# Placement of the first-layernorm square sums in the Scalar engine's unit loop of the language-model tower kernel

A Trainium2 kernel in raw Bass, reviewed for correctness before it was run.

## The reference

~~~python
import numpy as np
import jax
import jax.numpy as jnp
def _softmax(x, axis=-1):
    return jax.nn.softmax(x, axis=axis)
def _gelu(x):
    return jax.nn.gelu(x, approximate=True)
def _silu(x):
    return jax.nn.silu(x)
def _sigmoid(x):
    return jax.nn.sigmoid(x)
def _layernorm(x, axis=-1, eps=1e-05):
    m = jnp.mean(x, axis=axis, keepdims=True)
    v = jnp.var(x, axis=axis, keepdims=True)
    return (x - m) / jnp.sqrt(v + eps)
def _scatter_add(tgt, idx, src, axis=0):
    return tgt.at[idx].add(src)
def _segment_sum(src, seg, n):
    return jax.ops.segment_sum(src, seg, n)
kernel_name = 'mk_lm_tower_d1_tok_ids1024_r4_3a0e3d'
def setup_inputs(seed: int=0):
    np.random.seed(seed)
    _w = jnp.asarray
    def _rec_inputs():
        import jax
        import jax.numpy as jnp
        _rk = jax.random.key(seed)
        x = jax.random.randint(jax.random.fold_in(_rk, 1), (32, 512), 0, 267694, jnp.int32)
        return x
    x = _rec_inputs()
    def _L0_tok_setup():
        import jax, jax.numpy as jnp
        import numpy as np
        N_TOKEN = 267735
        CUTOFF_ENDS = [0, 5000, 10000, 50000, 267735]
        D_PROJ = 256
        DIV_VAL = 4
        EMB_SCALE = D_PROJ ** 0.5
        key = jax.random.key(seed)
        ks = jax.random.split(key, 9)
        inp = jax.random.randint(ks[0], (4, 512), 0, N_TOKEN, dtype=jnp.int64)
        d = {'inp': inp}
        for i in range(4):
            l, r = (CUTOFF_ENDS[i], CUTOFF_ENDS[i + 1])
            d_emb_i = 256 // DIV_VAL ** i
            d[f'emb{i}'] = jax.random.normal(ks[1 + i], (r - l, d_emb_i), dtype=jnp.float32) * 0.02
            d[f'proj{i}'] = jax.random.normal(ks[5 + i], (D_PROJ, d_emb_i), dtype=jnp.float32) * 0.02
        return d
    _L0_tok_all = _L0_tok_setup()
    _L0_tok_in = {k: v for k, v in _L0_tok_all.items() if k in ('emb0', 'emb1', 'emb2', 'emb3', 'proj0', 'proj1', 'proj2', 'proj3')}
    del _L0_tok_all
    def _L0_attn_setup():
        import jax, jax.numpy as jnp
        import numpy as np
        B, N, C = (8, 1024, 256)
        key = jax.random.key(seed)
        k1, k2, k3 = jax.random.split(key, 3)
        x = jax.random.normal(k1, (B, N, C), dtype=jnp.float32)
        w_qkv = jax.random.normal(k2, (3 * C, C), dtype=jnp.float32) * C ** (-0.5)
        w_conv1 = jax.random.normal(k3, (C,), dtype=jnp.float32) * C ** (-0.5)
        return {'x': x, 'w_qkv': w_qkv, 'w_conv1': w_conv1}
    _L0_attn_all = _L0_attn_setup()
    _L0_attn_in = {k: v for k, v in _L0_attn_all.items() if k in ('w_qkv', 'w_conv1')}
    del _L0_attn_all
    def _L0_ffn_setup():
        import jax, jax.numpy as jnp
        import numpy as np
        BLOCK_SIZE = 32
        FP6_E2M3_MAX = 7.5
        def _build_fp6_e2m3_grid():
            vals = set()
            for bits in range(64):
                s = bits >> 5 & 1
                e = bits >> 3 & 3
                m = bits & 7
                v = m / 8.0 if e == 0 else (1.0 + m / 8.0) * 2.0 ** (e - 1)
                vals.add(-v if s else v)
            return np.array(sorted(vals), dtype=np.float32)
        _GRID = jnp.asarray(_build_fp6_e2m3_grid())
        def _nearest_on_grid(x, grid):
            idx = jnp.clip(jnp.searchsorted(grid, x), 0, grid.shape[0] - 1)
            idx_lo = jnp.maximum(idx - 1, 0)
            v_hi = grid[idx]
            v_lo = grid[idx_lo]
            return jnp.where(jnp.abs(x - v_lo) <= jnp.abs(x - v_hi), v_lo, v_hi)
        def _mx_quantize(t, eps=1e-30):
            rows, K = t.shape
            blocks = t.reshape(rows, K // BLOCK_SIZE, BLOCK_SIZE)
            scales = jnp.maximum(jnp.max(jnp.abs(blocks), axis=-1) / FP6_E2M3_MAX, eps)
            q = _nearest_on_grid(blocks / scales[..., None], _GRID)
            return (q, scales)
        key = jax.random.key(seed)
        k1, k2, k3 = jax.random.split(key, 3)
        x = jax.random.normal(k1, (8, 2048, 256), dtype=jnp.float32)
        weight = jax.random.normal(k2, (256, 256), dtype=jnp.float32) * 0.02
        bias = jax.random.normal(k3, (256,), dtype=jnp.float32) * 0.02
        return {'x': x, 'weight': weight, 'bias': bias}
    _L0_ffn_all = _L0_ffn_setup()
    _L0_ffn_in = {k: v for k, v in _L0_ffn_all.items() if k in ('weight', 'bias')}
    del _L0_ffn_all
    return {'x': x, 'L0_tok_emb0': _L0_tok_in['emb0'], 'L0_tok_emb1': _L0_tok_in['emb1'], 'L0_tok_emb2': _L0_tok_in['emb2'], 'L0_tok_emb3': _L0_tok_in['emb3'], 'L0_tok_proj0': _L0_tok_in['proj0'], 'L0_tok_proj1': _L0_tok_in['proj1'], 'L0_tok_proj2': _L0_tok_in['proj2'], 'L0_tok_proj3': _L0_tok_in['proj3'], 'L0_attn_w_qkv': _L0_attn_in['w_qkv'], 'L0_attn_w_conv1': _L0_attn_in['w_conv1'], 'L0_ffn_weight': _L0_ffn_in['weight'], 'L0_ffn_bias': _L0_ffn_in['bias']}
def reference(x, L0_tok_emb0, L0_tok_emb1, L0_tok_emb2, L0_tok_emb3, L0_tok_proj0, L0_tok_proj1, L0_tok_proj2, L0_tok_proj3, L0_attn_w_qkv, L0_attn_w_conv1, L0_ffn_weight, L0_ffn_bias):
    import jax
    import jax.numpy as jnp
    def _L0_tok_ref(inp, emb0, emb1, emb2, emb3, proj0, proj1, proj2, proj3):
        import jax, jax.numpy as jnp
        import numpy as np
        N_TOKEN = 267735
        CUTOFF_ENDS = [0, 5000, 10000, 50000, 267735]
        D_PROJ = 256
        DIV_VAL = 4
        EMB_SCALE = D_PROJ ** 0.5
        embs = (emb0, emb1, emb2, emb3)
        projs = (proj0, proj1, proj2, proj3)
        flat = inp.reshape(-1)
        out = jnp.zeros((flat.shape[0], D_PROJ), dtype=emb0.dtype)
        for i in range(4):
            l, r = (CUTOFF_ENDS[i], CUTOFF_ENDS[i + 1])
            mask = (flat >= l) & (flat < r)
            idx = jnp.clip(flat - l, 0, embs[i].shape[0] - 1)
            e_i = embs[i][idx]
            e_i = jnpp_proj = jnp.einsum('nd,pd->np', e_i, projs[i])
            out = out + jnp.where(mask[:, None], e_i, jnp.zeros((), dtype=e_i.dtype))
        out = out.reshape(inp.shape + (D_PROJ,)) * jnp.asarray(EMB_SCALE, dtype=out.dtype)
        return out
    def _L0_attn_ref(x, w_qkv, w_conv1):
        import jax, jax.numpy as jnp
        import numpy as np
        B, N, C = (8, 1024, 256)
        b, n, c = x.shape
        scale = c ** (-0.5)
        qkv = jnp.einsum('bnc,dc->bnd', x, w_qkv)
        q = qkv[..., :c]
        k = qkv[..., c:2 * c]
        v = qkv[..., 2 * c:]
        agent = jnp.einsum('bnc,c->bn', q, w_conv1)
        agent_attn = jax.nn.softmax(jnp.einsum('bn,bnc->bc', agent * scale, k), axis=-1)
        agent_v = jax.nn.softmax(jnp.einsum('bc,bnc->bn', agent_attn, v), axis=-1)
        agent_v = jnp.einsum('bn,bnc->bc', agent_v, v)
        agent_tok = jax.nn.softmax(agent[:, :, None], axis=-1)
        return agent_tok * agent_v[:, None, :]
    def _L0_ffn_ref(x, weight, bias):
        import jax, jax.numpy as jnp
        import numpy as np
        BLOCK_SIZE = 32
        FP6_E2M3_MAX = 7.5
        def _build_fp6_e2m3_grid():
            vals = set()
            for bits in range(64):
                s = bits >> 5 & 1
                e = bits >> 3 & 3
                m = bits & 7
                v = m / 8.0 if e == 0 else (1.0 + m / 8.0) * 2.0 ** (e - 1)
                vals.add(-v if s else v)
            return np.array(sorted(vals), dtype=np.float32)
        _GRID = jnp.asarray(_build_fp6_e2m3_grid())
        def _nearest_on_grid(x, grid):
            idx = jnp.clip(jnp.searchsorted(grid, x), 0, grid.shape[0] - 1)
            idx_lo = jnp.maximum(idx - 1, 0)
            v_hi = grid[idx]
            v_lo = grid[idx_lo]
            return jnp.where(jnp.abs(x - v_lo) <= jnp.abs(x - v_hi), v_lo, v_hi)
        def _mx_quantize(t, eps=1e-30):
            rows, K = t.shape
            blocks = t.reshape(rows, K // BLOCK_SIZE, BLOCK_SIZE)
            scales = jnp.maximum(jnp.max(jnp.abs(blocks), axis=-1) / FP6_E2M3_MAX, eps)
            q = _nearest_on_grid(blocks / scales[..., None], _GRID)
            return (q, scales)
        batch_shape = x.shape[:-1]
        in_features = x.shape[-1]
        x2 = x.astype(jnp.float32).reshape(-1, in_features)
        w2 = weight.astype(jnp.float32)
        xq, xs = _mx_quantize(x2)
        wq, ws = _mx_quantize(w2)
        xd = (xq * xs[..., None]).reshape(x2.shape)
        wd = (wq * ws[..., None]).reshape(w2.shape)
        out = xd @ wd.T + bias
        return out.reshape(*batch_shape, -1)
    h = _L0_tok_ref(x, L0_tok_emb0, L0_tok_emb1, L0_tok_emb2, L0_tok_emb3, L0_tok_proj0, L0_tok_proj1, L0_tok_proj2, L0_tok_proj3)
    h = h + _L0_attn_ref(_layernorm(h, axis=-1), L0_attn_w_qkv, L0_attn_w_conv1)
    h = h + _L0_ffn_ref(_layernorm(h, axis=-1), L0_ffn_weight, L0_ffn_bias)
    return h
_drawn_inputs = setup_inputs
def setup_inputs(seed=0):
    import zlib
    import numpy as np
    out = dict(_drawn_inputs(seed))
    spreads = {}
    factors = {}
    for name, (base, spread) in spreads.items():
        noise = np.random.default_rng([zlib.crc32(name.encode()), seed]).standard_normal(out[name].shape)
        drawn = base * np.exp(spread * noise) if base else spread * noise
        out[name] = jnp.asarray(drawn.astype(out[name].dtype))
    for name, factor in factors.items():
        out[name] = (out[name] * factor).astype(out[name].dtype)
    return out
~~~

## The kernel before

This version passed the check below.

Parts that the change does not touch are left out, as marked.

~~~python
import numpy as np
import concourse.bass as bass
from concourse import mybir
from contextlib import ExitStack
F32 = mybir.dt.float32
BF16 = mybir.dt.bfloat16
FP8 = mybir.dt.float8e4
I32 = mybir.dt.int32
ALU = mybir.AluOpType
ACT = mybir.ActivationFunctionType
AX = mybir.AxisListType.X
P = 128
D = 256
EXT = D + 2
BATCHES, SEQ = 32, 512
TB = SEQ // P
TILES = BATCHES * TB
GB = 8
GT = GB * TB
GROUPS = BATCHES // GB
UB = 2
UNITS = BATCHES // UB
UG = GB // UB
OCT = 8
OCTETS = TILES // OCT
OG = GT // OCT
EMB_LEAD, SQ_LEAD = 8, 6
CUTS = (0, 5000, 10000, 50000, 267735)
HEAD = CUTS[2]
W2, W3 = 16, 4
SLOTS = W2 // W3
NARROW = W2 + W3
STACK = 6 * NARROW
ROWS3 = -(-(CUTS[4] - CUTS[3]) // SLOTS)
SLABS, SLAB, SM, SP_ = 10, 500, 4, 125
EMB_SCALE = 16.0
ATTN_SCALE = 1.0 / 16.0
LN_EPS = 1e-5
FP6_MAX = 7.5
Q_EPS = 1e-30
BLK = 32
NBLK = D // BLK
CT = 32
TO8 = 1.0 / 64.0
RSQRT_SEED = 0x5F3759DF
FROM = 2
def lm_tower(nc, tok, narrow, emb0, emb1, proj0, proj1, proj32, proj0T, proj1T, proj32T,
             w_qkv, w_conv1, ffn_w, ffn_b, out):
    head = nc.dram_tensor("head_rows", (HEAD, EXT), F32, kind="Internal").ap()
    with ExitStack() as ctx:
        def sb(name, shape, dt=F32):
            return ctx.enter_context(nc.sbuf_tensor(name, shape, dt))
        def sem(name):
            return ctx.enter_context(nc.semaphore(name))
        bank = [ctx.enter_context(nc.psum_tensor(f"bank{i}", [P, 512], F32)) for i in range(8)]
# ... lines 56 to 168 left out
        W_LOADS, SMALL_LOADS = 11, 6 + 3
# ... lines 170 to 218 left out
        def _(pool):
# ... lines 220 to 252 left out
            gather_blocks(2 * OG + 2)
            for o in range(2 * OG, OCTETS):
                gather_heads(o)
                if o + 3 < OCTETS:
                    gather_blocks(o + 3)
        @block.vector
        def _(dve):
# ... lines 260 to 318 left out
            STEPS_O = 7
# ... lines 320 to 475 left out
            STATS_U = 16
            def unit_stats(u, between):
                dve.wait_ge(sq2_done[0], UB * TB // 2 * (u + 1))
                dve.wait_ge(sq2_done[1], UB * TB // 2 * (u + 1))
                if u:
                    dve.wait_ge(xd_ready[0], u)
                    dve.wait_ge(xd_ready[1], u)
                dve.wait_ge(stat_step, stat(v.tensor_scalar(var2[:], ssq2[:], 1.0 / D, LN_EPS, ALU.mult, ALU.add)))
                rsqrt(rstd2[:], var2[:], nseed2[:], nt2[:], between)
                r2 = rstd2[:].unsqueeze(2).to_broadcast([P, UB * TB, NBLK])
                dve.wait_ge(amax_done, UB * (u + 1))
                at = stat(v.tensor_tensor(qs[:], amax[:], r2, ALU.mult))
                between(11)
                dve.wait_ge(stat_step, at)
                at = stat(v.tensor_scalar(qs[:], qs[:], 1.0 / FP6_MAX, Q_EPS, ALU.mult, ALU.max))
                between(12)
                dve.wait_ge(stat_step, at)
                at = stat(v.reciprocal(qk[:], qs[:]))
                between(13)
                dve.wait_ge(stat_step, at)
                v.tensor_scalar(qs[:], qs[:], 1.0 / TO8, None, ALU.mult)
                at = stat(v.tensor_tensor(qk[:], qk[:], r2, ALU.mult))
                between(14)
                dve.wait_ge(stat_step, at)
                at = stat(v.tensor_scalar(qk[:], qk[:], TO8, None, ALU.mult))
                between(15)
                dve.wait_ge(stat_step, at)
            def quantise(b):
                par = b % 2
                n = slice(b % UB * TB, (b % UB + 1) * TB)
                qb = q8[:, par].rearrange("p t (b c) -> p (t b) c", c=BLK)
                if b >= 2:
                    dve.wait_ge(xdT_pe, UB * (b - 1))
                v.tensor_tensor(qb, cen[:, b // UB % 2, n, :].rearrange("p t (b c) -> p (t b) c", c=BLK),
                                qk[:, n, :].rearrange("p t b -> p (t b)").unsqueeze(2)
                                .to_broadcast([P, TB * NBLK, BLK]), ALU.mult,
                                saturate=False).then_inc(q8_ready, 1)
                dve.wait_ge(q8_ready, b + 1)
                v.tensor_tensor(xd[:, par].rearrange("p t (b c) -> p (t b) c", c=BLK), qb,
                                qs[:, n, :].rearrange("p t b -> p (t b)").unsqueeze(2)
                                .to_broadcast([P, TB * NBLK, BLK]), ALU.mult).then_inc(xd_ready[par], 1)
            def add_out(b, pr):
                rows = h[:, b * TB + 2 * pr:b * TB + 2 * pr + 2, 0:D]
                dve.wait_ge(out_pe[pr], b + 1)
                v.tensor_tensor(rows, bank[5 + pr][:].rearrange("p (t c) -> p t c", t=2), rows,
                                ALU.add).then_inc(out_sum[pr], 1)
            def nothing(n):
                pass
            row_stats(0, nothing)
            copy_y(0)
            copy_yT(0)
            z_max(0)
            attn_of(0)
            copy_aT(0)
            copy_u(0)
            for r in range(GT):
                u_product(0, r)
                if r == GT // 2:
                    expand_octet(OG + 3)
            t_max(0)
            coef_r(0)
            expand_octet(EMB_LEAD)
            copy_r(0)
            copy_rT(0)
            copy_av(0)
            for k in range(UNITS + 2):
                g, s = k // UG, k % UG
                front, back, ahead, octet = k < UNITS, 1 <= k <= UNITS, g + 1 < GROUPS, k + EMB_LEAD + 1
                rows_early = front and s in (1, 2)
                def fill(n):
                    if n < STEPS_O and octet < OCTETS:
                        expand_step(octet, n)
                    if rows_early and 0 <= n - STEPS_O < TB:
                        add_av(UB * k, n - STEPS_O)
                    if s == 3 and ahead:
                        u_product(g + 1, 2 * n)
                        u_product(g + 1, 2 * n + 1)
                if back:
                    unit_stats(k - 1, fill)
                else:
                    for n in range(STATS_U):
                        fill(n)
                if s == 2 and ahead:
                    copy_yT(g + 1)
                if back and front and s == 0:
                    copy_rT(g)
                if back:
                    quantise(UB * (k - 1))
                if s == 2 and ahead:
                    z_max(g + 1)
                if s == 3 and ahead:
                    t_max(g + 1)
                if back and front and s == 0:
                    copy_av(g)
                if k >= 2:
                    for pr in range(2):
                        add_out(UB * (k - 1) - 1, pr)
                if s == 2 and ahead:
                    attn_of(g + 1)
                if front:
                    if not rows_early:
                        for i in range(TB):
                            add_av(UB * k, i)
                    if s == 1 and ahead:
                        row_stats(g + 1, lambda n: add_av(UB * k + 1, n) if n < TB else None)
                    else:
                        for i in range(TB):
                            add_av(UB * k + 1, i)
                    if s == 2 and ahead:
                        copy_aT(g + 1)
                    if s == 3 and ahead:
                        coef_r(g + 1)
                    block_max(UB * k)
                if back:
                    quantise(UB * (k - 1) + 1)
                if s == 2 and ahead:
                    copy_u(g + 1)
                if back:
                    for pr in range(2):
                        add_out(UB * (k - 1), pr)
                if s == 1 and ahead:
                    copy_y(g + 1)
                if s == 3 and ahead:
                    copy_r(g + 1)
                if front:
                    block_max(UB * k + 1)
        @block.scalar
        def _(act):
            s = nc.scalar
            act.sem_inc(h_sb, FROM)
            def copy_partsT(o):
                act.wait_ge(pT_pe, o + 1 + FROM)
                s.copy(partsT[:], bank[0][0:STACK, :].bitcast(BF16)).then_inc(pT_sb, 1)
            def copy_h(o, tiles):
                for i in tiles:
                    act.wait_ge(h_pe, OCT * o + i + 1)
                    s.copy(h[:, bass.ds(o * OCT + i, 1), :].rearrange("p a c -> p (a c)"),
                           bank[1 - i % 2][:, 0:EXT]).then_inc(h_sb, 1)
            def square_octet(o):
                act.wait_ge(head_in, 16 * OCT * (o + 1))
                for t in range(OCT * o, OCT * (o + 1)):
                    if t >= 2:
                        act.wait_ge(sq1_done[t % 2], t // 2)
                    s.activation(junk_sq1[:, t % 2, :], h[:, t, 0:D], ACT.Square, bias=h[:, t, D + 1:EXT],
                                 accum_out=ssq1[:, t:t + 1]).then_inc(sq1_done[t % 2], 1)
            def channel_exp(g):
                act.wait_ge(tokd_ready, g + 1)
                s.activation(toke[:], tokd[:], ACT.Exp).then_inc(toke_ready, 1)
                act.wait_ge(zmax_ready, g + 1)
                s.activation(attn_e[:], bank[7][0:GB, 0:D], ACT.Exp, bias=zmax[:],
                             accum_out=zsum[:]).then_inc(zexp_ready, 1)
            def token_exp(g):
                act.wait_ge(tmax_ready, g + 1)
                s.activation(p_e[:], bank[7][0:GB, :], ACT.Exp, bias=tmax[:],
                             accum_out=tsum[:]).then_inc(texp_ready, 1)
            def centre(b):
                if b >= 2 * UB:
                    act.wait_ge(q8_ready, b - 2 * UB + 1)
                act.wait_ge(h_added[b % 2], b // 2 + 1)
                for i in range(TB):
                    t = b * TB + i
                    last = s.activation(cen[:, b // UB % 2, b % UB * TB + i, :], h[:, t, 0:D], ACT.Identity,
                                        bias=h[:, t, D + 1:EXT])
                last.then_inc(cen_ready, 1)
            def square_batch(b):
                act.wait_ge(cen_ready, b + 1)
                if b >= UB:
                    act.wait_ge(q8_ready, b // UB * UB - 1)
                for i in range(TB):
                    n, at = b * TB + i, b % UB * TB + i
                    if n >= 2:
                        act.wait_ge(sq2_done[n % 2], n // 2)
                    s.activation(junk_sq2[:, n % 2, :], cen[:, b // UB % 2, at, :], ACT.Square,
                                 accum_out=ssq2[:, at:at + 1]).then_inc(sq2_done[n % 2], 1)
            def copy_xdT(pair):
                b, pr = pair // 2, pair % 2
                if b:
                    act.wait_ge(out_pe[pr], b)
                act.wait_ge(xdT_pe, pair + 1)
                s.copy(xdT[:, pr, :], bank[4][:]).then_inc(xdT_sb, 1)
            with act.Fori(0, OG) as o:
                copy_partsT(o)
                copy_h(o, range(OCT))
            for n in range(2):
                copy_partsT(OG + n)
                copy_h(OG + n, range(OCT))
                square_octet(2 * n)
                square_octet(2 * n + 1)
            channel_exp(0)
            copy_partsT(OG + 2)
            copy_h(OG + 2, range(OCT))
            token_exp(0)
            copy_partsT(OG + 3)
            copy_h(OG + 3, range(OCT))
            for k in range(UNITS + 1):
                g, sl = k // UG, k % UG
                front, back, ahead, octet, pair = k < UNITS, k >= 1, g + 1 < GROUPS, k + EMB_LEAD, 2 * UB * (k - 1)
                if octet < OCTETS:
                    copy_partsT(octet)
                    copy_h(octet, range(OCT))
                if k and k + SQ_LEAD < OCTETS:
                    square_octet(k + SQ_LEAD)
                early = front and sl in (1, 2)
                if early:
                    centre(UB * k)
                if back:
                    copy_xdT(pair)
                if sl == 2 and ahead:
                    channel_exp(g + 1)
                if sl == 3 and ahead:
                    token_exp(g + 1)
                if back:
                    copy_xdT(pair + 1)
                if front:
                    if not early:
                        centre(UB * k)
                    square_batch(UB * k)
                    centre(UB * k + 1)
                    square_batch(UB * k + 1)
                if back:
                    copy_xdT(pair + 2)
                    copy_xdT(pair + 3)
                if k == 0:
                    for o in range(OG, SQ_LEAD + 1):
                        square_octet(o)
        @block.tensor
        def _(pe):
            mm = nc.tensor.matmul
            pe.sem_inc(pT_pe, FROM)
            pe.wait_ge(w_in, 16 * W_LOADS)
            pe.wait_ge(qkv_centred, 1)
            for c in range(2):
                for k in range(2):
                    last = mm(bank[7][:, c:c + 1], wqkv[:, k, c * P:(c + 1) * P], w1col[:, k:k + 1],
                              start=(k == 0), stop=(k == 1))
            last.then_inc(gq_pe, 1)
            pe.wait_ge(gx_ready, 1)
            for dst, w in ((bank[7][:, 0:2], p0n[:, :, 0:P]), (bank[7][:, 2:4], p0n[:, :, P:D]),
                           (bank[7][0:64, 4:6], p1n[:]), (bank[7][0:NARROW, 6:8], p32n[:])):
                for k in range(2):
                    last = mm(dst, w[:, k, :], gx[:, k, :], start=(k == 0), stop=(k == 1))
            last.then_inc(ext_pe, 1)
            pe.wait_ge(const_ready, 1)
            pe.wait_ge(wx_ready, 1)
            def wide_products(s, n, par):
                for i in range(2):
                    pe.wait_ge((slab0_in, slab1_in)[i][par], 16 * (n + 1))
                    for m in range(SM):
                        rows = slice(m * SP_, (m + 1) * SP_)
                        pe.wait_ge(hp_sb, 2 * SM * s + i * SM + m + 1)
                        dst = bank[3 + m][0:SP_, 0:EXT]
                        if i == 0:
                            mm(dst, slab0[par][:, 0, rows], w0x[:, 0, :], start=True, stop=False)
                            last = mm(dst, slab0[par][:, 1, rows], w0x[:, 1, :], start=False, stop=True)
                        else:
                            last = mm(dst, slab1[par][:, 0, rows], w1x[:], start=True, stop=True)
                        last.then_inc(hp_pe, 1)
            def turn_parts(o):
                pe.wait_ge(parts_ready, o + 1)
                pe.wait_ge(h_sb, OCT * o + FROM)
                for i in range(OCT):
                    last = nc.tensor.transpose(bank[0][0:STACK, i * 64:(i + 1) * 64].bitcast(BF16),
                                               parts[:, i, :], ident_b[:])
                last.then_inc(pT_pe, 1)
            def embed_tiles(o, tiles):
                for i in tiles:
                    if i == 0:
                        pe.wait_ge(pT_sb, o + 1)
                    pe.wait_ge(h_sb, OCT * o + i - 1 + FROM)
                    mm(bank[1 - i % 2][:, 0:EXT], partsT[:, i * P:(i + 1) * P], wstack[:],
                       start=True, stop=True).then_inc(h_pe, 1)
            with pe.Fori(0, SLABS // 2) as n:
                for par in range(2):
                    wide_products(2 * n + par, n, par)
            pe.wait_ge(small_in, 16 * SMALL_LOADS)
            with pe.Fori(0, OG) as o:
                turn_parts(o)
                embed_tiles(o, range(OCT))
            pe.wait_ge(hp_sb, 2 * SM * SLABS + SM)
            for c in range(2):
                for k in range(2):
                    last = nc.tensor.transpose(bank[2][:, (2 * c + k) * P:(2 * c + k + 1) * P],
                                               wqkv[:, 2 + k, c * P:(c + 1) * P], ident[:])
            last.then_inc(kT_pe, 1)
            for c in range(2):
                for k in range(2):
                    last = nc.tensor.transpose(bank[3][:, (2 * c + k) * P:(2 * c + k + 1) * P],
                                               wqkv[:, 4 + k, c * P:(c + 1) * P], ident[:])
            last.then_inc(vT_pe, 1)
            pe.wait_ge(fd_ready, 1)
            for c in range(2):
                for k in range(2):
                    last = nc.tensor.transpose(bank[4][:, (2 * c + k) * P:(2 * c + k + 1) * P],
                                               fw[:, k, c * P:(c + 1) * P], ident[:])
            last.then_inc(fT_pe, 1)
            for o in (OG, OG + 1):
                turn_parts(o)
                embed_tiles(o, range(OCT))
            pe.wait_ge(kT_sb, 1)
            pe.wait_ge(vT_sb, 1)
            pe.wait_ge(wprep_done, 1)
            def group_sum(g):
                for j in range(GB):
                    for i in range(TB):
                        last = mm(bank[7][CT * i:CT * (i + 1), 0:D], coef[:, (j * TB + i) * CT:(j * TB + i + 1) * CT],
                                  h[:, g * GT + j * TB + i, 0:D], start=(j == 0), stop=(j == GB - 1))
                return last
            def fold_turn(src):
                for k in range(2):
                    last = mm(bank[7][:, k * GB:(k + 1) * GB], src[:, k * P:(k + 1) * P], fold[:], start=True, stop=True)
                return last
            def small(lhsT, w, n):
                for k in range(2):
                    last = mm(bank[7][0:GB, 0:n], lhsT[:, k, :], w[:, k, 0:n], start=(k == 0), stop=(k == 1))
                return last
            def y_products(g):
                pe.wait_ge(coefY_ready, g + 1)
                group_sum(g).then_inc(y_pe, 1)
            def fold_y(g):
                pe.wait_ge(y_ready, g + 1)
                fold_turn(y_sb).then_inc(yT_pe, 1)
            def z_product(g):
                pe.wait_ge(yT_sb, g + 1)
                small(yT, wkT, D).then_inc(z_pe, 1)
            def turn_attn(g):
                pe.wait_ge(attn_ready, g + 1)
                for k in range(2):
                    last = nc.tensor.transpose(bank[7][:, k * GB:(k + 1) * GB], attn[:, k * P:(k + 1) * P],
                                               ident[0:GB, 0:GB])
                last.then_inc(aT_pe, 1)
            def u_small(g):
                pe.wait_ge(aT_sb, g + 1)
                small(aT, wv, D).then_inc(u_pe, 1)
            def spread_u(g, j):
                pe.wait_ge(u_ready, g + 1)
                if j >= 2:
                    pe.wait_ge(t_done[1], (g * GT + (j - 1) * TB) // 2)
                elif g:
                    pe.wait_ge(h_added[j], UG * g - 1)
                mm(bank[2 + j % 2][:, 0:D], ident[0:GB, j:j + 1].to_broadcast([GB, P]), u_sb[:],
                   start=True, stop=True).then_inc(ubc_pe[j % 2], 1)
            def turn_t(g):
                pe.wait_ge(t_done[0], GT // 2 * (g + 1))
                pe.wait_ge(t_done[1], GT // 2 * (g + 1))
                for i in range(TB):
                    last = nc.tensor.transpose(bank[7][0:GB, i * P:(i + 1) * P],
                                               tsc[:].rearrange("p (j i) -> p i j", i=TB)[:, i, :], ident[:])
                last.then_inc(tT_pe, 1)
            def turn_e(g):
                pe.wait_ge(texp_ready, g + 1)
                for i in range(TB):
                    last = nc.tensor.transpose(bank[7][:, i * GB:(i + 1) * GB], p_e[:, i * P:(i + 1) * P],
                                               ident[0:GB, 0:GB])
                last.then_inc(eT_pe, 1)
            def r_products(g):
                pe.wait_ge(coefR_ready, g + 1)
                group_sum(g).then_inc(r_pe, 1)
            def fold_r(g):
                pe.wait_ge(r_ready, g + 1)
                fold_turn(r_sb).then_inc(rT_pe, 1)
            def av_small(g):
                pe.wait_ge(rT_sb, g + 1)
                small(rT, wvT, EXT).then_inc(av_pe, 1)
            def spread_av(k):
                g, s = k // UG, k % UG
                pe.wait_ge(av_ready, g + 1)
                for b in range(UB * k, UB * (k + 1)):
                    if k == 0:
                        pe.wait_ge(t_done[1], GT // 2)
                    elif s == UG - 1 and g + 1 < GROUPS:
                        pe.wait_ge(t_done[1], GT // 2 * (g + 2))
                    else:
                        pe.wait_ge(h_added[b % 2], k)
                    mm(bank[2 + b % 2][:, 0:EXT], ident[0:GB, b % GB:b % GB + 1].to_broadcast([GB, P]), av_sb[:],
                       start=True, stop=True).then_inc(avbc_pe[b % 2], 1)
            def turn_pair(pair):
                b, pr = pair // 2, pair % 2
                if pr == 0:
                    pe.wait_ge(xd_ready[b % 2], b // 2 + 1)
                if pair:
                    pe.wait_ge(xdT_sb, pair)
                for i in range(2):
                    for k in range(2):
                        last = nc.tensor.transpose(bank[4][:, (2 * i + k) * P:(2 * i + k + 1) * P],
                                                   xd[:, b % 2, 2 * pr + i, k * P:(k + 1) * P], ident[:])
                last.then_inc(xdT_pe, 1)
            def out_pair(pair):
                b, pr = pair // 2, pair % 2
                pe.wait_ge(xdT_sb, pair + 1)
                if b:
                    pe.wait_ge(out_sum[pr], b)
                for i in range(2):
                    dst = bank[5 + pr][:, i * D:(i + 1) * D]
                    mm(dst, ones3[:], bias3[:], start=True, stop=False)
                    for k in range(2):
                        last = mm(dst, xdT[:, pr, (2 * i + k) * P:(2 * i + k + 1) * P], wdT[:, k, :],
                                  start=False, stop=(k == 1))
                last.then_inc(out_pe[pr], 1)
            y_products(0)
            fold_y(0)
            z_product(0)
            turn_attn(0)
            u_small(0)
            turn_parts(OG + 2)
            for j in range(GB):
                spread_u(0, j)
                embed_tiles(OG + 2, [j])
            turn_t(0)
            turn_e(0)
            turn_parts(OG + 3)
            r_products(0)
            fold_r(0)
            av_small(0)
            embed_tiles(OG + 3, range(OCT))
            turn_parts(EMB_LEAD)
            for k in range(UNITS + 1):
                g, s = k // UG, k % UG
                front, back, ahead, octet, pair = k < UNITS, k >= 1, g + 1 < GROUPS, k + EMB_LEAD, 2 * UB * (k - 1)
                for n in range(OCT):
                    if s == 3 and ahead and n >= 3:
                        spread_u(g + 1, n)
                    if octet < OCTETS:
                        embed_tiles(octet, [n])
                if s == 3 and ahead:
# ... lines 900 to 935 left out
                if s == 3 and ahead:
                    fold_r(g + 1)
                if octet + 1 < OCTETS:
                    turn_parts(octet + 1)
                if back:
# ... lines 941 to 945 left out
def kernel(**inputs):
# ... lines 947 to 966 left out
    aps = [nc.dram_tensor(k, v.shape, mybir.dt.from_np(v.dtype), kind="ExternalInput").ap() for k, v in arrays.items()]
    out = nc.dram_tensor("out", (BATCHES, SEQ, D), F32, kind="ExternalOutput").ap()
# ... lines 969 to 972 left out
~~~

## The change

In trips k = 1..9 of its unit loop the Scalar engine squares one octet of embedding rows ahead of need, for the first layernorm's row variances. The change moves `square_octet(k + SQ_LEAD)` from the front of the trip to its end. The embedding copies, centring, squaring and transposed-activation copies of the current trip are then issued first. The lead-ahead work fills the time afterwards, and the set of octets squared stays the same.

~~~diff
--- before.py
+++ after.py
@@ -672,10 +672,8 @@
                 front, back, ahead, octet, pair = k < UNITS, k >= 1, g + 1 < GROUPS, k + EMB_LEAD, 2 * UB * (k - 1)
                 if octet < OCTETS:
                     copy_partsT(octet)
                     copy_h(octet, range(OCT))
-                if k and k + SQ_LEAD < OCTETS:
-                    square_octet(k + SQ_LEAD)
                 early = front and sl in (1, 2)
                 if early:
                     centre(UB * k)
                 if back:
@@ -694,8 +692,10 @@
                     square_batch(UB * k + 1)
                 if back:
                     copy_xdT(pair + 2)
                     copy_xdT(pair + 3)
+                if k and k + SQ_LEAD < OCTETS:
+                    square_octet(k + SQ_LEAD)
                 if k == 0:
                     for o in range(OG, SQ_LEAD + 1):
                         square_octet(o)
         @block.tensor
~~~

## The check

The check is the build for the chip, then a run in the instruction-level simulator with its race detector on. The run must end, and the outputs must be finite and agree with the reference within bounds. The ways it can end:

A. it passes
B. a data race: two accesses to the same memory (SBUF, PSUM or DRAM) that nothing orders, a PSUM bank conflict among them
C. a semaphore race: a wait that different increments can meet, or an increment or clear that is not ordered with a wait and can change what the wait sees
D. deadlock or hang: instructions wait on each other for ever, whether the build finds the cycle, the simulator stops, or the run times out
E. NaN or inf turns up in an output or on the way
F. wrong values: finite, but they differ from the reference by more than the check allows
G. a read of memory that was never written or still holds another tile's data, or an access out of bounds
H. the build refuses the kernel: no space, an operand or instruction that the hardware rules do not allow, or a check of the builder such as low-precision accumulation
I. the chip stops the program with an error

## The review, before the run

**What moves.** Only the program order of the Scalar engine's queue changes. The octets squared are still 0–3 in the prologue, 4–6 at `k == 0`, and `k + 6` for k = 1..9, in ascending order. The `sq1_done` totals are therefore unchanged, and so is the waiting pattern on `junk_sq1`.

**Safe by inspection**
- `junk_sq1[:, t % 2]`: the wait `sq1_done[t % 2] >= t // 2` is the same, and the tiles keep the same order.
- Inputs of the squares: `head_in >= 16 * OCT * (o + 1)` still guards the gathered columns of `h`. Later issue cannot make that read too early.
- `ssq1[:, t]`: each column has one writer.
- Against `add_av`, which rewrites rows of `h`: octet 7 holds tiles 56..63, in group 1. Unit 1 rewrites batches 2 and 3, which are tiles 8..15. There is no overlap.
- Shapes, dtypes, PSUM banks and numerics are untouched.

**The doubtful place: when the squares are consumed.** `row_stats(g + 1, ...)` runs on the Vector engine at `s == 1`, so at k = 1, 5 and 9. Its body is among the omitted lines. It must produce the group's row statistics from `ssq1`, because `copy_y(g + 1)` follows in the same trip and `y_products` waits on `coefY_ready`.

Group 1 is tiles 32..63, which with `OG = 4` are octets 4..7. Before the loop reaches k = 1, octets 0..6 are squared. That is 56 tiles, so each `sq1_done` stands at 28. The group needs 64 tiles, 32 per parity. The missing octet is `k + SQ_LEAD` = 7, squared in trip k = 1 itself. The lead has no slack, so placement inside the trip matters.

**Trip k = 1, Vector engine**
1. `unit_stats(0, fill)`, with `add_av(2, …)` inside `fill`.
2. `quantise(0)`.
3. `row_stats(1, …)`, which needs `sq1_done` at 32 in each parity. Its `between` callback issues `add_av(3, n)`.
4. `block_max(2)`.
5. `quantise(1)`.

**Trip k = 1, Scalar engine, after the change**
1. Embedding copies, then `centre(2)`, satisfied by `add_av(2)`.
2. `copy_xdT(0)` and `copy_xdT(1)`, satisfied by `quantise(0)` through the Tensor engine.
3. `square_batch(2)`, which needs `q8_ready >= 1`; this is met.
4. `centre(3)`, which waits `h_added[1] >= 2`. That comes from `add_av(3)`, issued only inside `row_stats(1)`.
5. `square_batch(3)`, then `copy_xdT(2)`, which waits `xdT_pe >= 3`. `turn_pair(2)` first waits `xd_ready[1] >= 1`, which comes from `quantise(1)`, after `row_stats(1)`.
6. `copy_xdT(3)`, and only then `square_octet(7)`.

This is a cycle. The Vector engine's `row_stats(1)` waits for octet 7. Octet 7 sits behind `centre(3)` and `copy_xdT(2)` on the in-order Scalar queue. Both of those wait for Vector work that is inside or after `row_stats(1)`.

The hidden body does not rescue it. If `row_stats` waits at its top, the Scalar engine stops at `centre(3)`. If the wait sits late enough for every `add_av(3)` to issue, the Scalar engine stops at `copy_xdT(2)`, because `quantise(1)` comes after the whole call. The only escape would be not waiting for octet 7, which would have left the previous version's read of `ssq1` unordered.

In the old order `square_octet(7)` preceded `centre(2)`, and its own waits concerned only the head gathers and its own semaphores. The loop was therefore open.

No semaphore clear is moved, and nothing before the stall touches memory in a new order. A race report or a wrong value ahead of the hang is unlikely.

**Least trust:** `square_octet(k + SQ_LEAD)` placed after `copy_xdT(pair + 3)`, against `row_stats(g + 1, ...)` at `s == 1`.

Chances: A 3%, B 1%, C 1%, D 93%, E 0.5%, F 0.5%, G 0.5%, H 0.3%, I 0.2%.

Forecast: D

## The result

The version deadlocked.

~~~text
DeadlockException: Deadlock detected!
simulate(): machine quiescent with 44 timeline(s) still parked — deadlock:
  core 0 I-1548: parked on SemWait { wait: SyncWait { sync_type: semaphore, id: 136, ant_name: Some("sq1_done0"), wait_mode: sem_ge_imm, wait_value: Some(32), wait_reg: None }, receive_overhead_ns: 11 }
  core 0 I-169: parked on SemWait { wait: SyncWait { sync_type: semaphore, id: 184, ant_name: Some("out_sum0"), wait_mode: sem_ge_reg, wait_value: None, wait_reg: Some("SP_tmp_166") }, receive_overhead_ns: 0 }
  core 0 I-3452: parked on SemWait { wait: SyncWait { sync_type: semaphore, id: 174, ant_name: Some("h_added1"), wait_mode: sem_ge_imm, wait_value: Some(2), wait_reg: None }, receive_overhead_ns: 8 }
  core 0 I-3453: parked on DeviceAcquire { device: Engine { engine: Activation, component: WAIT_STAGE }, role: OTHER, parts: DeviceParts { mask: 65535, mode: 0 } }
  core 0 I-3454: parked on DeviceAcquire { device: Engine { engine: Activation, component: WAIT_STAGE }, role: OTHER, parts: DeviceParts { mask: 65535, mode: 0 } }
  core 0 I-3455: parked on DeviceAcquire { device: Engine { engine: Activation, component: WAIT_STAGE }, role: OTHER, parts: DeviceParts { mask: 65535, mode: 0 } }
  core 0 I-3458: parked on DeviceAcquire { device: Engine { engine: Activation, component: WAIT_STAGE }, role: OTHER, parts: DeviceParts { mask: 65535, mode: 0 } }
  core 0 I-4880: parked on DeviceAcquire { device: Engine { engine: PE, component: WAIT_STAGE }, role: OTHER, parts: DeviceParts { mask: 65535, mode: 0 } }
  core 0 I-4880: parked on SemWait { wait: SyncWait { sync_type: semaphore, id: 145, ant_name: Some("coefY_ready"), wait_mode: sem_ge_imm, wait_value: Some(2), wait_reg: None }, receive_overhead_ns: 29 }
  core 0 I-4881: parked on DeviceAcquire { device: Engine { engine: PE, component: WAIT_STAGE }, role: OTHER, parts: DeviceParts { mask: 65535, mode: 0 } }
  core 0 I-4882: parked on DeviceAcquire { device: Engine { engine: PE, component: WAIT_STAGE }, role: OTHER, parts: DeviceParts { mask: 65535, mode: 0 } }
  core 0 I-4883: parked on DeviceAcquire { device: Engine { engine: PE, component: WAIT_STAGE }, role: OTHER, parts: DeviceParts { mask: 65535, mode: 0 } }
  core 0 I-4884: parked on DeviceAcquire { device: Engine { engine: PE, component: WAIT_STAGE }, role: OTHER, parts: DeviceParts { mask: 65535, mode: 0 } }
  core 0 I-4885: parked on DeviceAcquire { device: Engine { engine: PE, component: WAIT_STAGE }, role: OTHER, parts: DeviceParts { mask: 65535, mode: 0 } }
[cut]
~~~

## The repair

A later version passed the same check. Against the failing version:

~~~diff
--- before.py
+++ after.py
@@ -664,18 +664,20 @@
             channel_exp(0)
             copy_partsT(OG + 2)
             copy_h(OG + 2, range(OCT))
             token_exp(0)
             copy_partsT(OG + 3)
             copy_h(OG + 3, range(OCT))
             for k in range(UNITS + 1):
                 g, sl = k // UG, k % UG
                 front, back, ahead, octet, pair = k < UNITS, k >= 1, g + 1 < GROUPS, k + EMB_LEAD, 2 * UB * (k - 1)
+                if k and k + SQ_LEAD < OCTETS:
+                    square_octet(k + SQ_LEAD)
                 if octet < OCTETS:
                     copy_partsT(octet)
                     copy_h(octet, range(OCT))
                 early = front and sl in (1, 2)
                 if early:
                     centre(UB * k)
                 if back:
                     copy_xdT(pair)
                 if sl == 2 and ahead:
@@ -687,20 +689,18 @@
                 if front:
                     if not early:
                         centre(UB * k)
                     square_batch(UB * k)
                     centre(UB * k + 1)
                     square_batch(UB * k + 1)
                 if back:
                     copy_xdT(pair + 2)
                     copy_xdT(pair + 3)
-                if k and k + SQ_LEAD < OCTETS:
-                    square_octet(k + SQ_LEAD)
                 if k == 0:
                     for o in range(OG, SQ_LEAD + 1):
                         square_octet(o)
         @block.tensor
         def _(pe):
             mm = nc.tensor.matmul
             pe.sem_inc(pT_pe, FROM)
             pe.wait_ge(w_in, 16 * W_LOADS)
             pe.wait_ge(qkv_centred, 1)
~~~

## Which parts matter

Each of these was run through the same check:

- only the part of the repair at lines 673 to 673 (from `if octet < OCTETS:`) of the failing version: failed with a data race ("RaceCondition: Single-core race (core 0) / WRITE(junk_sq1) without proper synchronization with prior op WRITE(junk_sq1) which is Activation instruction #194, but this WRITE is only synchronized with Activation instructions through #192. / Prior Instruction I-3491 : ACT Activation wait:S[sq1_done0]>=28 out=[dt.float32@junk_sq1_set:[[512, 128], [1, 256]], dt.float32@ssq1_set+56:[[128, 128], [1, 1]]] in=[dt.float32@h_set+14448:[[33024, 128], [1, 256]], dt.float32@h_set+14705:[[33024, 128], [1, 1]], 1, 0] func=ActivationFunctionType.Square  update:S[sq1_done")
- only the part of the repair at lines 696 to 697 (from `if k and k + SQ_LEAD < OCTETS:`) of the failing version: deadlocked, as before

## Why

**The fault.** The change puts `square_octet(k + SQ_LEAD)` after `copy_xdT(pair + 3)` at the end of the Scalar engine's trip. In trips where `s == 1` and a next group exists (k = 1, 5 and 9), the Vector engine needs that octet before it will release Scalar work earlier in the same trip.

**The count.** Group 1 is tiles 32..63, with octet 7 as its last octet. Octets 0..3 are squared before the loop and octets 4..6 at `k == 0`. That is 56 tiles, so each `sq1_done` stands at 28. Having all 64 tiles squared means 32 per parity, and the missing octet is `k + SQ_LEAD` = 7 in trip k = 1.

**Code order in trip k = 1**
- Vector: `unit_stats(0, fill)` with `add_av(2, n)`, then `quantise(0)`, then `row_stats(1, …)` whose callback issues `add_av(3, n)`, then `quantise(1)`.
- Scalar: `centre(2)`, `copy_xdT(0)`, `copy_xdT(1)`, `square_batch(2)`, then `centre(3)`, `square_batch(3)`, `copy_xdT(2)`, `copy_xdT(3)`, and last `square_octet(7)`.

The Vector engine waits in `row_stats(1)` for octet 7. The Scalar engine waits in `centre(3)` for `h_added[1] >= 3 // 2 + 1 = 2`, which `add_av(3, …)` must supply. Each holds what the other needs.

**The message.** It shows both ends: I-1548 on `sq1_done0` at 32, and I-3452 on `h_added1` at 2, with the next four listed, I-3453, I-3454, I-3455 and I-3458, parked in the Activation wait stage. The Tensor engine's I-4880 waits for `coefY_ready` at 2, which is the wait of `y_products(1)`. That and the `out_sum0` wait fit consequences of the stall rather than its cause.

The body of `row_stats` is left out and the message names no engine for I-1548. A Scalar wait for the same value exists, at tile 64 (`t // 2` = 32). It belongs to octet 8 in trip k = 2, which the Scalar engine had not reached. The Vector engine is therefore the strong inference.

**The repair.** It has two parts, and both are needed.
- Line 673 part: `square_octet(7)` now precedes every wait on trip-1 Vector work. This breaks the cycle.
- Lines 696–697 part: the late call is removed. Kept beside the early call, it squares each of octets 7 to 15 twice.

The partial runs agree. With only the insertion, a race on `junk_sq1` is reported. The prior write goes to `ssq1_set+56`, which is tile 56, under `sq1_done0 >= 28`. In a second pass over octet 7 the semaphore has already reached 32, so `sq1_done[t % 2] >= t // 2` no longer proves that the previous write of that slot finished. That the race lies in the second pass is inferred; the racing write itself is not identified.

With only the removal, octets 7 and up are never squared. `sq1_done` then cannot pass 28, and the run deadlocked again, this time for want of a producer.

The repair is a cure: it changes no wait and hides no access. Placing the squares ahead of `copy_partsT` and `copy_h` is not essential. The version before the change ran them after those copies and passed.

**Not settled.** The exact line of the wait in `row_stats` is not shown. Trips k = 5 (octet 11) and k = 9 (octet 15) have the same zero slack and should stall the same way, but the failing run never got there (not run).

## On a chip

The same harm is to be expected on a chip: two in-order queues would wait on semaphores that neither can raise, and the run would end in a timeout. This rests on the code and on the Trainium skill's "Debugging Trainium Hangs", which lists an unsatisfiable set of semaphore waits as a cause of hangs; no chip run is shown.

## The review in hindsight

The review was right in both letter and mechanism. The deciding step was the count: 56 tiles squared before trip k = 1 gives 28 per parity, the group needs 32, and so "The lead has no slack, so placement inside the trip matters."

It then listed both engines' trip in order and found that `centre(3)` "waits `h_added[1] >= 2`", supplied only by work inside `row_stats(1)`. The tool printed exactly those two values, 32 and 2.

It also handled the omitted body of `row_stats` soundly, by showing that either position of its wait closes a cycle, at `centre(3)` or at `copy_xdT(2)`. The run took the first of these. No real flaw shows.

## What to carry to other kernels

When work is moved later within one engine's loop trip, find its consumer on the other engines and count how many trips of lead it has. If the lead is zero, list every wait the work now sits behind and check that none of them depends on the consumer. Move a producer whole: here, leaving a second copy raced on `junk_sq1`, by inference because the count-based guard was already met, and removing it without replacement deadlocked.
